# A change to a kernel

A Trainium2 kernel in Tile. Each change is traced through the code before it is run; then its result is given, and at the end why.

## The kernel

This version passes the check below. Parts that the changes do not touch are left out, as marked.

~~~python
import math
from contextlib import ExitStack
import concourse.bass as bass
import concourse.tile as tile
from concourse import mybir
from concourse.bass import ds
from concourse._compat import with_exitstack
F32 = mybir.dt.float32
BF = mybir.dt.bfloat16
I32 = mybir.dt.int32
AF = mybir.ActivationFunctionType
OP = mybir.AluOpType
AX = mybir.AxisListType
# ... lines 14 to 23 stand in the diff
@with_exitstack
def gnn_kernel(ctx: ExitStack, tc: tile.TileContext, x, src, dst, ea, Ws, Wes, a_srcs, a_dsts, a_edges,
               biases, mid_ws, theta_w, phi_w, fc1_w, bn0_g, bn0_b, bn1_g, bn1_b, out, E):
    nc = tc.nc
    N, D = x.shape
    L = Ws.shape[0]
    ED = Wes.shape[1]
    MID = mid_ws.shape[0]
    CE = src.shape[1]
    EP = P * CE
    NB = -(-N // P)
# ... lines 35 to 47 stand in the diff
    nc.gpsimd.iota(iota, pattern=[[1, P]], base=0, channel_multiplier=0, allow_small_or_imprecise_dtypes=True)
    pcol = const.tile([P, 1], F32, name="pcol")
    nc.gpsimd.iota(pcol, pattern=[[0, 1]], base=0, channel_multiplier=1, allow_small_or_imprecise_dtypes=True)
    ident = const.tile([P, P], F32, name="ident")
    nc.vector.tensor_scalar(ident, iota, pcol, None, op0=OP.is_equal)
    onesq = const.tile([P, P], F32, name="onesq")
    nc.vector.memset(onesq, 1.0)
    onec = onesq[:, 0:1]
# ... lines 56 to 58 left out
    nc.vector.tensor_copy(iotab, iota)
    identb = const.tile([P, P], BF, name="identb")
    nc.vector.tensor_copy(identb, ident)
# ... lines 62 to 76 stand in the diff
    neq_d = dram.tile([Q // GQ, P, GQ, P], BF, name="neq_d")
    eqt_d = dram.tile([Q // GQ, P, GQ, P], BF, name="eqt_d")
    table = dram.tile([NT, HW], F32, name="table")
# ... lines 80 to 82 left out
    e0_d = dram.tile([C // G, P, G * P], F32, name="e0_d")
# ... lines 84 to 90 left out
        nc.sync.dma_start(t, bass.AP(tensor=vec.tensor, offset=vec.offset, ap=[[1, vec.shape[-1]], [1, 1]]))
    def regs(row, q0, n, engine, top):
# ... lines 93 to 98 stand in the diff
        return a[:, :, None].to_broadcast([P, n, w])
    def norm_relu(h, xt, pool):
# ... lines 101 to 106 left out
        nc.scalar.activation(m, m, AF.Sqrt, bias=epsc, scale=1.0 / D)
# ... lines 108 to 110 left out
    def to_features(hT, h, psum):
        for t in range(0, NB, 4):
            n = min(4, NB - t)
            ps = psum.tile([P, 4, P], F32, name="tf")
# ... lines 115 to 117 left out
    with tc.tile_pool(name="gat", bufs=1) as gp:
# ... lines 119 to 121 left out
        adE = gp.tile([P, Q], F32, name="adE")
        t0E = gp.tile([P, Q], F32, name="t0E")
        ael = gp.tile([P, C], F32, name="ael")
# ... lines 125 to 151 stand in the diff
            if TAIL:
                nc.vector.memset(xt[:, NF, :], 0.0)
# ... lines 154 to 164 stand in the diff
            nc.sync.dma_start(dsti, dst)
            srcu = sp.tile([P, CE], I32, name="srcu")
# ... lines 167 to 178 left out
            VB = sp.tile([P, 8 * L], F32, name="VB")
            nc.vector.memset(VB, 0.0)
            for k in range(8):
# ... lines 182 to 194 stand in the diff
            nc.vector.tensor_tensor(dstf, dstf, fill, OP.add)
            EC = 64
            for c in range(0, CE, EC):
# ... lines 198 to 200 left out
                ps = pp.tile([P, EC * L], F32, name="aep", bufs=2)
# ... lines 202 to 223 left out
            def halves(v, lo, hi):
                t = sp.tile([P, CE], I32, name="hti")
                nc.vector.tensor_single_scalar(t, v, P - 1, op=OP.bitwise_and)
                nc.vector.tensor_copy(lo, t)
                nc.vector.tensor_single_scalar(t, v, 7, op=OP.arith_shift_right)
                nc.vector.tensor_copy(hi, t)
# ... lines 230 to 235 stand in the diff
            nxf = sp.tile([P, 1], F32, name="nxf")
            nc.vector.memset(nxf, BIG)
# ... lines 238 to 244 left out
            up = pp.tile([P, 512], F32, name="bp", bufs=2)
# ... lines 246 to 250 left out
            with tc.If(unsorted > 0):
                key, slot = dstf, fill
                mask = sp.tile([P, CE], I32, name="mask")
                before = sp.tile([P, P], F32, name="before")
# ... lines 255 to 270 left out
                    tq = pp.tile([P, 512], F32, name="bp", bufs=2)
# ... lines 272 to 294 left out
                for c in range(0, CE, EC):
                    n = min(EC, CE - c)
                    rc = sw.tile([P, EC, R], F32, name="rec", bufs=3)
                    nc.sync.dma_start(rc[:, :n], old[:, c:c + n, :])
                    records(rc[:, :n, :], c, n)
# ... lines 300 to 307 stand in the diff
            nc.tensor.matmul(cp[:, 0, :], upto, nv, start=True, stop=True)
# ... lines 309 to 318 stand in the diff
            nc.vector.tensor_copy(tl, ni)
            be = sp.tile([P, 3, NB], F32, name="be")
            nc.vector.tensor_tensor_scan(be[:, 0, :], onesq[:, :NB], tl, 0.0, OP.mult, OP.add)
# ... lines 322 to 325 left out
            nc.vector.scalar_tensor_tensor(be[:, 2, :], be[:, 1, :], float(-K * P), be[:, 2, :], op0=OP.mult, op1=OP.add)
            bt = sp.tile([NB, 3, P], F32, name="bt")
            tp = pp.tile([P, 512], F32, name="bp", bufs=2)
# ... lines 329 to 334 stand in the diff
            tb = sp.tile([P, Q], F32, name="tb")
            for c in range(0, Q, 512):
                n = min(512, Q - c)
                tp = pp.tile([P, 512], F32, name="bp", bufs=2)
# ... lines 339 to 344 left out
            for r, w in enumerate((HW, L, P, 3 * P)):
                nc.vector.tensor_scalar(tbi[32 * r:32 * r + 1], tb[32 * r:32 * r + 1], float(w), None, op0=OP.mult)
            nc.vector.tensor_scalar(tb128, tb, float(P), None, op0=OP.mult)
            nc.gpsimd.iota(posb, pattern=[[K * P, Q]], base=0, channel_multiplier=K, allow_small_or_imprecise_dtypes=True)
# ... lines 349 to 355 stand in the diff
                n = min(512, Q - c)
                tp = pp.tile([P, 512], F32, name="bp", bufs=2)
                nc.tensor.matmul(tp[:, :n], bt[:, 2, :], tboh[:, c:c + n], start=True, stop=True)
                nc.vector.tensor_tensor(posb[:, c:c + n], posb[:, c:c + n], tp[:, :n], OP.add)
# ... lines 360 to 438 stand in the diff
            nc.vector.tensor_tensor(aeloop, ael5, last_bc(rd, NB, L), OP.mult)
        def heads(l, lp, pp):
            w = lp.tile([P, HW], F32, name="w")
            nc.sync.dma_start(w[:, :D], Ws[l])
            for k, a in ((D, a_dsts), (D + 1, a_srcs)):
# ... lines 444 to 446 left out
                nc.vector.scalar_tensor_tensor(wj, w[:, :D], 1.0, ab, op0=OP.mult, op1=OP.mult,
                                               accum_out=w[:, k:k + 1])
            for t in range(0, NB, 3):
                n = min(3, NB - t)
                ps = pp.tile([P, 3, HW], F32, name="hp")
# ... lines 452 to 455 left out
            nc.vector.tensor_copy(nod[:, 1, :], hb[:, :, D + 1])
            nc.vector.memset(hb[:, :, D:D + 1], 1.0)
            nc.sync.dma_start(table[:NP, :].rearrange("(t q) w -> q t w", q=P), hb)
        def attention(l):
            with tc.tile_pool(name="nod", bufs=1) as lp, tc.tile_pool(name="nodp", bufs=2, space=PSUM) as pp:
                nc.scalar.dma_start(ael, ae_d[l])
                if l:
                    heads(l, lp, pp)
                nc.vector.tensor_tensor(nod[:, 1, :], nod[:, 1, :], aeloop[:, :, l], OP.add)
                for k, to in ((0, adE), (1, t0E)):
                    tp = pp.tile([NB, P], F32, name="ntp")
                    nc.tensor.transpose(tp, nod[:, k, :], ident)
                    nT = lp.tile([NB, P], F32, name="nT", bufs=2)
                    nc.scalar.copy(nT, tp)
                    for c in range(0, Q, 512):
                        n = min(512, Q - c)
                        ps = pp.tile([P, 512], F32, name="ep")
                        nc.tensor.matmul(ps[:, :n], nT, tboh[:, c:c + n], start=True, stop=True)
                        nc.scalar.copy(to[:, c:c + n], ps[:, :n])
                rem = lp.tile([P, Q], F32, name="rem")
# ... lines 476 to 508 stand in the diff
                    nc.vector.tensor_tensor_scan(TS[:, q0 + 1:q0 + 1 + GQ], rst, tm, TS[:, q0:q0 + 1], OP.add, OP.max)
                    u = ep.tile([P, 2, GQ], F32, name="u")
                    nc.vector.tensor_tensor(u[:, 0, :], TS[:, sl], rst, OP.add)
# ... lines 512 to 516 left out
                    cor = ep.tile([P, GQ], F32, name="cor")
                    nc.vector.tensor_tensor(cor, m[:, 0, :], m[:, 1, :], OP.subtract)
# ... lines 519 to 527 stand in the diff
                    nc.vector.tensor_tensor(v, t, last_bc(am[:, :, 0], GQ, K), OP.add)
                    nc.vector.scalar_tensor_tensor(v, v, SLOPE_ATT, v, op0=OP.mult, op1=OP.max)
                    nc.vector.tensor_tensor(v, v, last_bc(am[:, :, 1], GQ, K), OP.subtract)
                    ex = ep.tile([P, GQ, K], F32, name="ex")
                    nc.scalar.activation(ex, v, AF.Exp)
# ... lines 533 to 552 stand in the diff
            bb = lp.tile([P, D], F32, name="bb")
            bc_row(bb, biases[l])
            nc.vector.tensor_tensor(cn, hb[:, :, :D], last_bc(rd, NB, D), OP.mult)
            nc.vector.tensor_tensor(cn, cn, mid_bc(bb, NB, D), OP.add)
        with tc.tile_pool(name="row", bufs=1) as sp, tc.tile_pool(name="roww", bufs=3) as sw, \
                tc.tile_pool(name="rowp", bufs=1, space=PSUM) as pp:
            rows(sp, sw, pp)
            with tc.tile_pool(name="ln1", bufs=1) as lp, tc.tile_pool(name="ln1p", bufs=1, space=PSUM) as p1:
# ... lines 561 to 563 left out
        with tc.tile_pool(name="fo", bufs=1) as lp, tc.tile_pool(name="fp", bufs=2, space=PSUM) as pp:
# ... lines 565 to 568 left out
        for i in range(MID):
            attention(i + 1)
            with tc.tile_pool(name="mid", bufs=1) as lp, tc.tile_pool(name="midw", bufs=2) as lw, \
                    tc.tile_pool(name="midp", bufs=2, space=PSUM) as pp:
# ... lines 573 to 590 left out
                    py = pp.tile([P, 4 * P], F32, name="py")
# ... lines 592 to 597 left out
        with tc.tile_pool(name="res", bufs=1) as lp:
# ... lines 599 to 606 left out
    with tc.tile_pool(name="ec", bufs=1) as gp:
        A = gp.tile([P, NB, D], F32, name="A")
        Af = A.rearrange("p b d -> p (b d)")
        h2 = gp.tile([P, NB, D], F32, name="h2")
        A3 = gp.tile([P, NB, 3, D], BF, name="A3")
        A3f = A3.rearrange("p b k d -> p (b k d)")
# ... lines 613 to 618 left out
        S0, SC0, S1, PAD, MU1, V1, SC1, SH1, T0, T1 = (sc[:, k:k + 1] for k in range(10))
        with tc.tile_pool(name="ecn", bufs=1) as lp, tc.tile_pool(name="ecp", bufs=2, space=PSUM) as pp:
# ... lines 621 to 649 left out
            nc.vector.tensor_tensor(Bt, A, A3[:, :, 0, :], OP.subtract)
            nc.vector.tensor_copy(A3[:, :, 1, :], Bt)
# ... lines 652 to 684 stand in the diff
            nc.vector.reciprocal(T0, T0)
            nc.vector.tensor_tensor(to, T0, gamma, OP.mult)
        scale_of(SC0, S0, bn[:, 0:1])
        npad = float(C * P - E)
        with tc.tile_pool(name="p2", bufs=3) as ep, tc.tile_pool(name="p2p", bufs=4, space=PSUM) as pp:
            nc.vector.tensor_scalar(T1, bn[:, 1:2], 0.0, None, op0=OP.max)
            ps = pp.tile([P, 1], F32, name="padp", bufs=1)
            nc.tensor.matmul(ps, fT, T1, start=True, stop=True)
# ... lines 693 to 699 stand in the diff
                for q in range(G // 4):
                    ps = pp.tile([P, 512], F32, name="eps")
# ... lines 702 to 707 stand in the diff
            nc.vector.tensor_scalar(MU1, MU1, 1.0 / E, None, op0=OP.mult)
            nc.vector.tensor_scalar(T1, MU1, -1.0, None, op0=OP.mult)
# ... lines 710 to 721 left out
            nc.vector.tensor_tensor(SH1, SC1, T1, OP.mult)
            nc.vector.tensor_tensor(SH1, SH1, bn[:, 3:4], OP.add)
# ... lines 724 to 739 stand in the diff
                nc.sync.dma_start(neq, neq_d[i])
# ... lines 741 to 768 stand in the diff
            nc.sync.dma_start(out[:NF * P, :].rearrange("(t q) d -> q t d", q=P), A[:, :NF, :])
            if TAIL:
# ... lines 771 to 774 left out
def kernel(**inputs):
# ... lines 776 to 792 left out
    for name in _INS:
        arrays[f"in_{name}_dram"] = a[name]
        args.append(nc.dram_tensor(f"in_{name}_dram", a[name].shape, _mybir.dt.from_np(a[name].dtype),
                                   kind="ExternalInput").ap())
    args.append(nc.dram_tensor("out_0_dram", a['x'].shape, _mybir.dt.float32, kind="ExternalOutput").ap())
# ... lines 798 to 801 left out
~~~

## The check

Each version is built for the chip and then run in the instruction-level simulator with its race detector on. The run must end, and the outputs must be finite and agree with the reference within bounds. A version can fail by a data race, a semaphore race, a deadlock, NaN or inf, wrong values, a read of memory that it has not written, or a refusal by the build. The simulator fills memory that was never written with NaN and refuses most reads of bytes that still belong to an earlier tile. Tile gives a tile its slot at its first write; tiles of one tag take their slots in the order in which the code first writes them, while other ready work may be reordered; a deadlock over slots is found when the kernel is built. The race detector takes semaphore waits and drains, with what follows from them, as order. Queue order serves between TensorE's matmuls and transposes, except in the row-tile case below; on another engine it does not order a compute instruction's write after an earlier compute instruction's read, whatever the distance. It also counts as data races, when nothing orders them, two engines on one PSUM bank and 32-partition quadrant, reads included; two matmuls from different row tiles of one tiling mode into one bank and quadrant; and two Pool instructions in which different Q7 cores both read or both write the same 16 partitions, the cores being counted from each operand's start partition. A wait on an engine's compute instruction covers its earlier compute instructions. Most reads of SBUF or PSUM bytes last written under another tensor's name are refused, padding included.

## Change 1, to the kernel above

~~~diff
--- before.py
+++ after.py
@@ -14,10 +14,12 @@
 PSUM = bass.MemoryType.PSUM
 DVE = mybir.EngineType.DVE
 ACT = mybir.EngineType.Activation
+PE = mybir.EngineType.PE
 P = 128
-K = 2
+K = 4
 G = 16
 GQ = G // K
+RQ = 16
 R = 8
 BIG = 1.0e30
 ALPHA, THETA, SLOPE_ATT, SLOPE_MID, EPS = 0.2, 0.2, 0.2, 0.01, 1e-5
@@ -35,13 +37,14 @@
     NF, TAIL = N // P, N % P
     Q = ((E + (K - 1) * N) // K + (P - 1) * NB) // P
     Q = -(-Q // GQ) * GQ
+    QM = min(Q, GQ * -(-((2 * E + (K - 1) * N) // (2 * K * P) + NB // 2 + 1) // GQ))
     C = K * Q
     NP = NB * P
     HW = D + 2
     ZROW = NP
     NT = 2 * NP + 1
-    S = (EP + 4) * R
-    assert L == 5 and D == P and K == 2 and ED * 8 == P and CE >= P
+    S = (EP + 2 * K) * R
+    assert L == 5 and D == P and K == 4 and ED * 8 == P and CE >= P
     const = ctx.enter_context(tc.tile_pool(name="const", bufs=1))
     dram = ctx.enter_context(tc.tile_pool(name="dram", bufs=1, space=bass.MemoryType.DRAM))
     iota = const.tile([P, P], F32, name="iota")
@@ -62,15 +65,16 @@
     epsc = const.tile([P, 1], F32, name="epsc")
     nc.vector.memset(epsc, EPS)
     srci = const.tile([P, C], I32, name="srci")
-    va = const.tile([P, C], F32, name="va")
     dl = const.tile([P, Q], F32, name="dl")
     reset = const.tile([P, Q], F32, name="reset")
     tboh = const.tile([NB, Q], F32, name="tboh")
     tbi = const.tile([97, Q], I32, name="tbi")
     deg = const.tile([P, NB], F32, name="deg")
+    padn = const.tile([P, NB], F32, name="padn")
+    more = const.tile([1, 1], I32, name="more")
     outdeg = const.tile([P, NB], F32, name="outdeg")
     aeloop = const.tile([P, NB, L], F32, name="aeloop")
-    rec_d = dram.tile([2 * S // (K * R), K * R], F32, name="rec_d")
+    rec_d = dram.tile([S // R, K * R], F32, name="rec_d")
     lin = [dram.tile([EP, R], F32, name=f"lin{k}") for k in range(2)]
     vd = dram.tile([ED, L], F32, name="vd")
     ae_d = dram.tile([L, P, C], F32, name="ae_d")
@@ -93,6 +97,14 @@
         _, r = nc.values_load_multi_w_load_instructions(
             tbi[32 * row:32 * row + 1, ds(q0, n)], engines=[engine], min_val=0, max_val=top, skip_runtime_bounds_check_because="tile buckets are below NB")
         return r
+    def over(step, do):
+        for q0 in range(0, QM, step):
+            do(q0, min(step, QM - q0))
+        if QM < Q:
+            n = nc.values_load_multi_w_load_instructions(more, min_val=0, max_val=Q, skip_runtime_bounds_check_because="a count of blocks")[1][0]
+            with tc.If(n > 0):
+                for q0 in range(QM, Q, step):
+                    do(q0, min(step, Q - q0))
     def mid_bc(a, n, w):
         return a[:, None, :].to_broadcast([P, n, w])
     def last_bc(a, n, w):
@@ -125,27 +137,26 @@
         TS = gp.tile([P, Q + 1], F32, name="TS")
         nod = gp.tile([P, 2, NB], F32, name="nod")
         R6 = gp.tile([P, Q, 6], BF, name="R6")
-        oneb = gp.tile([P, 1], BF, name="oneb")
-        nc.vector.memset(oneb, 1.0)
         zr = gp.tile([P, HW], F32, name="zr")
         nc.vector.memset(zr, 0.0)
         nc.scalar.dma_start(table[ZROW:ZROW + 1, :], zr[:1])
         nc.scalar.dma_start(btable[ZROW:ZROW + 1, :], zr[:1, :D])
         nc.scalar.dma_start(table[NP + 1:, :].rearrange("(t q) w -> q t w", q=P), mid_bc(zr, NB, HW))
-        slo, shi = (R6.rearrange("p q k -> p (q k)")[:, k * CE:(k + 1) * CE] for k in range(2))
-        posb, vos, tb128 = adE, t0E, TS[:, 1:]
-        def count(to, lo, hi, sw, pp):
+        slo = gp.tile([P, CE], BF, name="slo")
+        shi = gp.tile([P, CE], BF, name="shi")
+        posb, vos, tb128, padq = adE, t0E, TS[:, 1:], R6[:, :, 0]
+        def count(to, lo, hi, sw, pp, c0=0, c1=CE):
             po = pp.tile([P, NB], F32, name="po", bufs=1)
-            for c in range(0, CE, G):
-                n = min(G, CE - c)
+            for c in range(c0, c1, G):
+                n = min(G, c1 - c)
                 ol = sw.tile([P, G, P], BF, name="ol", bufs=2)
                 nc.vector.tensor_tensor(ol[:, :n], mid_bc(iotab, n, P), last_bc(lo[:, c:c + n], n, P), OP.is_equal)
                 oo = sw.tile([P, G, NB], BF, name="oo", bufs=2)
                 nc.vector.tensor_tensor(oo[:, :n], mid_bc(iotab[:, :NB], n, NB), last_bc(hi[:, c:c + n], n, NB), OP.is_equal)
                 for j in range(n):
-                    nc.tensor.matmul(po, ol[:, j, :], oo[:, j, :], start=(c + j == 0), stop=(c + j == CE - 1))
+                    nc.tensor.matmul(po, ol[:, j, :], oo[:, j, :], start=(c + j == c0), stop=(c + j == c1 - 1))
                 yield
-            nc.vector.tensor_copy(to, po)
+            nc.vector.tensor_tensor(to, to, po, OP.add)
         def first(lp, pp):
             xt = hbf[:, :NB * D].rearrange("p (b d) -> p b d", d=D)
             hn = lp.tile([P, NB, D], F32, name="hn")
@@ -154,11 +165,12 @@
             rows_in(xt, x)
             norm_relu(hn, xt, lp)
             to_features(xT, hn, pp)
-        def three(to, v, tmp):
-            nc.vector.tensor_copy(to[:, :, 0], v)
-            nc.vector.tensor_tensor(tmp, v, to[:, :, 0], OP.subtract)
-            nc.vector.tensor_copy(to[:, :, 1], tmp)
-            nc.vector.tensor_tensor(to[:, :, 2], tmp, to[:, :, 1], OP.subtract)
+        def three(to, v, tmp=None):
+            tmp = v if tmp is None else tmp
+            nc.vector.tensor_copy(to[..., 0], v)
+            nc.vector.tensor_tensor(tmp, v, to[..., 0], OP.subtract)
+            nc.vector.tensor_copy(to[..., 1], tmp)
+            nc.vector.tensor_tensor(to[..., 2], tmp, to[..., 1], OP.subtract)
         with tc.tile_pool(name="sort", bufs=1) as sp, tc.tile_pool(name="sortw", bufs=2) as sw, \
                 tc.tile_pool(name="sortp", bufs=1, space=PSUM) as pp:
             dsti = sp.tile([P, CE], I32, name="dsti")
@@ -182,13 +194,16 @@
                 nc.sync.dma_start(VB[ED * k:ED * (k + 1), L * k:L * (k + 1)], vd)
             rf = rec_d.rearrange("a b -> (a b)")
             def records(t, c, n):
-                for o, q in ((0, nc.sync), (S - R, nc.scalar)):
-                    q.dma_start(rf[o:o + EP * R].rearrange("(p w) -> p w", p=P)[:, c * R:(c + n) * R], t.rearrange("p c r -> p (c r)"))
-            tailp = sp.tile([1, 5, R], F32, name="tailp")
+                for k in range(K):
+                    o = k * (S - R)
+                    (nc.scalar if k % 2 else nc.sync).dma_start(rf[o:o + EP * R].rearrange("(p w) -> p w", p=P)[:, c * R:(c + n) * R], t.rearrange("p c r -> p (c r)"))
+            tailp = sp.tile([1, 3 * K, R], F32, name="tailp")
             nc.vector.memset(tailp, 0.0)
             nc.vector.memset(tailp[:, :, 0:2], float(NP))
-            for o, n in ((0, 3), (S - R, 5)):
-                nc.sync.dma_start(rf[o + EP * R:o + (EP + n) * R].rearrange("(a w) -> a w", a=1), tailp[:, :n].rearrange("a c r -> a (c r)"))
+            for k in range(K):
+                o = k * (S - R) + EP * R
+                n = ((k + 1) * (S - R) if k < K - 1 else K * S) - o
+                nc.sync.dma_start(rf[o:o + n].rearrange("(a w) -> a w", a=1), tailp[:, :n // R].rearrange("a c r -> a (c r)"))
             fill, dstf, cum = (xT[:, k * CE:(k + 1) * CE] for k in range(3))
             nc.vector.tensor_copy(dstf, dsti)
             nc.vector.tensor_scalar(fill, dstf, 0.0, float(NP + 1), op0=OP.is_lt, op1=OP.mult)
@@ -230,6 +245,8 @@
             dlo = sp.tile([P, CE], BF, name="dlo")
             dhi = sp.tile([P, CE], BF, name="dhi")
             halves(dsti, dlo, dhi)
+            nc.vector.memset(deg, 0.0)
+            nc.vector.memset(outdeg, 0.0)
             for _ in count(deg, dlo, dhi, sw, pp):
                 pass
             halves(srcu, slo, shi)
@@ -300,8 +317,9 @@
             ni = sp.tile([P, NB], I32, name="ni")
             nv = sp.tile([P, NB], F32, name="nv")
             nc.vector.tensor_scalar(ni, deg, float(K - 1), None, op0=OP.add)
-            nc.vector.tensor_single_scalar(ni, ni, 1, op=OP.arith_shift_right)
+            nc.vector.tensor_single_scalar(ni, ni, K.bit_length() - 1, op=OP.arith_shift_right)
             nc.vector.tensor_copy(nv, ni)
+            nc.vector.scalar_tensor_tensor(padn, nv, float(K), deg, op0=OP.mult, op1=OP.subtract)
             upto = sp.tile([P, P], F32, name="upto")
             nc.vector.tensor_scalar(upto, iota, pcol, None, op0=OP.is_ge)
             cp = pp.tile([P, 3, NB], F32, name="cp")
@@ -309,10 +327,7 @@
             nc.tensor.matmul(cp[:, 1, :], onesq, nv, start=True, stop=True)
             nc.tensor.matmul(cp[:, 2, :], onesq, deg, start=True, stop=True)
             vo = sp.tile([P, NB], F32, name="vo")
-            nc.vector.tensor_copy(ni, deg)
-            nc.vector.tensor_single_scalar(ni, ni, 1, op=OP.bitwise_and)
-            nc.vector.tensor_scalar(vo, ni, -1.0e6, 1.0e6, op0=OP.mult, op1=OP.add)
-            nc.vector.tensor_tensor(vo, vo, cp[:, 0, :], OP.add)
+            nc.vector.tensor_copy(vo, cp[:, 0, :])
             tl = sp.tile([P, NB], F32, name="tl")
             nc.vector.tensor_scalar(ni, cp[:, 1, :], float(P - 1), None, op0=OP.add)
             nc.vector.tensor_single_scalar(ni, ni, 7, op=OP.arith_shift_right)
@@ -329,6 +344,7 @@
             for k in range(3):
                 nc.tensor.transpose(tp[:NB, k * P:(k + 1) * P], be[:, k, :], ident)
             nc.vector.tensor_copy(bt.rearrange("b k p -> b (k p)"), tp[:NB, :3 * P])
+            nc.vector.tensor_scalar(more, be[0:1, 0, NB - 1:NB], float(-QM), 0.0, op0=OP.add, op1=OP.max)
             ge = sp.tile([NB, Q], F32, name="ge")
             nc.gpsimd.iota(ge, pattern=[[1, Q]], base=0, channel_multiplier=0, allow_small_or_imprecise_dtypes=True)
             nc.vector.tensor_scalar(ge, ge, bt[:, 0, 0:1], None, op0=OP.is_ge)
@@ -349,7 +365,10 @@
             qi = sp.tile([P, Q], F32, name="qi")
             nc.gpsimd.iota(qi, pattern=[[P, Q]], base=0, channel_multiplier=0, allow_small_or_imprecise_dtypes=True)
             ov = sp.tile([NB, P], F32, name="ov")
+            op = sp.tile([NB, P], F32, name="op")
             tp = pp.tile([P, 512], F32, name="bp", bufs=2)
+            nc.tensor.transpose(tp[:NB, P:2 * P], padn, ident)
+            nc.vector.tensor_copy(op, tp[:NB, P:2 * P])
             nc.tensor.transpose(tp[:NB, :P], vo, ident)
             nc.vector.scalar_tensor_tensor(ov, bt[:, 1, :], float(P), tp[:NB, :P], op0=OP.mult, op1=OP.add)
             for c in range(0, Q, 512):
@@ -360,79 +379,84 @@
                 tp = pp.tile([P, 512], F32, name="bp", bufs=2)
                 nc.tensor.matmul(tp[:, :n], ov, tboh[:, c:c + n], start=True, stop=True)
                 nc.vector.tensor_tensor(vos[:, c:c + n], tp[:, :n], qi[:, c:c + n], OP.subtract)
+                tp = pp.tile([P, 512], F32, name="bp", bufs=2)
+                nc.tensor.matmul(tp[:, :n], op, tboh[:, c:c + n], start=True, stop=True)
+                nc.scalar.copy(padq[:, c:c + n], tp[:, :n])
         def rows(sp, sw, pp):
-            more = count(outdeg, slo, shi, sw, pp)
             ael5 = sp.tile([P, NB, L], F32, name="ael5")
             nc.vector.memset(ael5, 0.0)
             d5 = ael5.rearrange("p b k -> p (b k)")
-            for q0 in range(0, Q, GQ):
-                sl = slice(q0, q0 + GQ)
-                cm = sw.tile([P, GQ, P], BF, name="cm")
-                nc.vector.tensor_tensor(cm, mid_bc(iota, GQ, P), last_bc(vos[:, sl], GQ, P), OP.is_ge)
-                pn = pp.tile([P, GQ], F32, name="pn")
-                for j in range(GQ):
-                    nc.tensor.matmul(pn[:, j:j + 1], cm[:, j, :], oneb, start=True, stop=True)
-                nf = sw.tile([P, GQ], F32, name="nf")
-                nc.vector.tensor_tensor(nf, posb[:, sl], pn, OP.subtract)
-                ix = sw.tile([P, 2, GQ], I32, name="ix")
-                nc.vector.tensor_scalar(ix[:, 0, :], nf, float(EP), None, op0=OP.min)
-                nc.vector.tensor_single_scalar(ix[:, 1, :], ix[:, 0, :], 1, op=OP.arith_shift_right)
-                nc.vector.tensor_single_scalar(ix[:, 0, :], ix[:, 0, :], 1, op=OP.bitwise_and)
-                rowi = sw.tile([P, GQ], I32, name="rowi")
-                nc.vector.scalar_tensor_tensor(rowi, ix[:, 0, :], float(S // (K * R)), ix[:, 1, :], op0=OP.mult, op1=OP.add)
-                rg = sw.tile([P, GQ, K, R], F32, name="rg", bufs=4)
-                for j in range(GQ):
+            def some(q0, n):
+                sl = slice(q0, q0 + n)
+                cm = sw.tile([P, RQ, P], BF, name="cm")
+                nc.vector.tensor_tensor(cm[:, :n], mid_bc(iota, n, P), last_bc(vos[:, sl], n, P), OP.is_ge)
+                pn = pp.tile([P, RQ], F32, name="pn")
+                for j in range(n):
+                    nc.tensor.matmul(pn[:, j:j + 1], cm[:, j, :], padq[:, q0 + j:q0 + j + 1], start=True, stop=True)
+                nf = sw.tile([P, RQ], F32, name="nf")
+                nc.vector.tensor_tensor(nf[:, :n], posb[:, sl], pn[:, :n], OP.subtract)
+                ix = sw.tile([P, 2, RQ], I32, name="ix")
+                nc.vector.tensor_scalar(ix[:, 0, :n], nf[:, :n], float(EP), None, op0=OP.min)
+                nc.vector.tensor_single_scalar(ix[:, 1, :n], ix[:, 0, :n], K.bit_length() - 1, op=OP.arith_shift_right)
+                nc.vector.tensor_single_scalar(ix[:, 0, :n], ix[:, 0, :n], K - 1, op=OP.bitwise_and)
+                rowi = sw.tile([P, RQ], I32, name="rowi")
+                nc.vector.scalar_tensor_tensor(rowi[:, :n], ix[:, 0, :n], float(S // (K * R)), ix[:, 1, :n], op0=OP.mult, op1=OP.add)
+                rg = sw.tile([P, RQ, K, R], F32, name="rg", bufs=3)
+                for j in range(n):
                     nc.gpsimd.indirect_dma_start(
                         out=rg[:, j, :, :].rearrange("p k r -> p (k r)"), out_offset=None, in_=rec_d,
                         in_offset=bass.IndirectOffsetOnAxis(ap=rowi[:, j:j + 1], axis=0))
-                nc.vector.tensor_tensor(dl[:, sl], rg[:, :, 0, 1], tb128[:, sl], OP.subtract)
-                c0 = K * q0
-                vq = va[:, c0:c0 + G].rearrange("p (q k) -> p q k", k=K)
-                nc.vector.tensor_scalar(vq[:, :, 0], dl[:, sl], float(P), None, op0=OP.is_lt)
-                nc.vector.tensor_tensor(vq[:, :, 1], rg[:, :, 1, 1], rg[:, :, 0, 1], OP.is_equal)
-                nc.vector.tensor_tensor(vq[:, :, 1], vq[:, :, 1], vq[:, :, 0], OP.mult)
-                s = sw.tile([P, GQ, K], F32, name="s")
-                fl = sw.tile([P, GQ], F32, name="fl")
-                nc.vector.scalar_tensor_tensor(fl, rg[:, :, 0, 1], 1.0, vq[:, :, 0], op0=OP.add, op1=OP.mult)
-                nc.vector.scalar_tensor_tensor(s[:, :, 0], rg[:, :, 0, 0], float(-ZROW), vq[:, :, 0], op0=OP.add, op1=OP.mult)
-                nc.vector.scalar_tensor_tensor(s[:, :, 1], rg[:, :, 1, 0], float(-ZROW), fl, op0=OP.add, op1=OP.subtract)
-                nc.vector.tensor_tensor(s[:, :, 1], s[:, :, 1], vq[:, :, 1], OP.mult)
-                nc.vector.tensor_tensor(s[:, :, 1], s[:, :, 1], fl, OP.add)
-                nc.vector.tensor_scalar(srci[:, c0:c0 + G], s.rearrange("p q k -> p (q k)"), float(ZROW), None, op0=OP.add)
-                vs = va[:, c0:c0 + G]
-                ng = sw.tile([P, G], F32, name="ng")
-                nc.vector.tensor_scalar(ng, vs, -1.0, BIG, op0=OP.add, op1=OP.mult)
-                val = sw.tile([P, G, L], F32, name="val")
-                nc.vector.tensor_tensor(val, rg.rearrange("p q k r -> p (q k) r")[:, :, 2:2 + L], last_bc(vs, G, L), OP.mult)
-                aes = sw.tile([P, L, G], F32, name="aes")
-                nc.vector.tensor_tensor(aes.rearrange("p l t -> p t l"), val, last_bc(ng, G, L), OP.add)
-                nc.sync.dma_start(ae_d[:, :, c0:c0 + G].rearrange("l p t -> p l t"), aes)
-                v2 = sw.tile([P, GQ, L], F32, name="v2")
-                vk = val.rearrange("p (q k) l -> p q k l", k=K)
-                nc.vector.tensor_tensor(v2, vk[:, :, 0, :], vk[:, :, 1, :], OP.add)
-                oh = sw.tile([P, GQ, P], BF, name="oh")
-                nc.vector.tensor_tensor(oh, mid_bc(iota, GQ, P), last_bc(dl[:, sl], GQ, P), OP.is_equal)
-                neq = sw.tile([P, GQ, P], BF, name="neqw")
-                nc.scalar.activation(neq, oh, AF.Identity, bias=onec, scale=-1.0)
-                nc.scalar.dma_start(neq_d[q0 // GQ], neq)
-                ohf = sw.tile([P, GQ, P], F32, name="ohf")
-                nc.scalar.copy(ohf, oh)
-                tq = pp.tile([P, GQ, P], BF, name="tq", bufs=2)
-                for j in range(GQ):
-                    nc.tensor.transpose(tq[:, j, :], oh[:, j, :], identb)
-                eqt = sw.tile([P, GQ, P], BF, name="eqtw")
-                nc.scalar.copy(eqt, tq)
-                nc.sync.dma_start(eqt_d[q0 // GQ], eqt)
-                p5 = pp.tile([P, GQ, L], F32, name="p5")
-                for j in range(GQ):
-                    nc.tensor.matmul(p5[:, j, :], ohf[:, j, :], v2[:, j, :], start=True, stop=True)
-                r5 = regs(1, q0, GQ, DVE, (NB - 1) * L)
-                for j in range(GQ):
+                c0, m = K * q0, K * n
+                d0 = rg[:, :n, 0, 1]
+                nc.vector.tensor_tensor(dl[:, sl], d0, tb128[:, sl], OP.subtract)
+                va = sw.tile([P, RQ, K], F32, name="va")
+                vf = va.rearrange("p q k -> p (q k)")[:, :m]
+                nc.vector.tensor_scalar(va[:, :n, 0], dl[:, sl], float(P), None, op0=OP.is_lt)
+                nc.vector.tensor_tensor(va[:, :n, 1:], rg[:, :n, 1:, 1], last_bc(d0, n, K - 1), OP.is_equal)
+                nc.vector.tensor_tensor(va[:, :n, 1:], va[:, :n, 1:], last_bc(va[:, :n, 0], n, K - 1), OP.mult)
+                s = sw.tile([P, RQ, K], F32, name="s")
+                fl = sw.tile([P, RQ, 1], F32, name="fl")
+                nc.vector.scalar_tensor_tensor(fl[:, :n, 0], d0, 1.0, va[:, :n, 0], op0=OP.add, op1=OP.mult)
+                flb = last_bc(fl[:, :n, 0], n, K - 1)
+                nc.vector.scalar_tensor_tensor(s[:, :n, 0], rg[:, :n, 0, 0], float(-ZROW), va[:, :n, 0], op0=OP.add, op1=OP.mult)
+                nc.vector.scalar_tensor_tensor(s[:, :n, 1:], rg[:, :n, 1:, 0], float(-ZROW), flb, op0=OP.add, op1=OP.subtract)
+                nc.vector.tensor_tensor(s[:, :n, 1:], s[:, :n, 1:], va[:, :n, 1:], OP.mult)
+                nc.vector.tensor_tensor(s[:, :n, 1:], s[:, :n, 1:], flb, OP.add)
+                nc.vector.tensor_scalar(srci[:, c0:c0 + m], s.rearrange("p q k -> p (q k)")[:, :m], float(ZROW), None, op0=OP.add)
+                ng = sw.tile([P, RQ * K], F32, name="ng")
+                nc.vector.tensor_scalar(ng[:, :m], vf, -1.0, BIG, op0=OP.add, op1=OP.mult)
+                val = sw.tile([P, RQ * K, L], F32, name="val")
+                nc.vector.tensor_tensor(val[:, :m], rg.rearrange("p q k r -> p (q k) r")[:, :m, 2:2 + L], last_bc(vf, m, L), OP.mult)
+                aes = sw.tile([P, L, RQ * K], F32, name="aes")
+                nc.vector.tensor_tensor(aes[:, :, :m].rearrange("p l t -> p t l"), val[:, :m], last_bc(ng[:, :m], m, L), OP.add)
+                nc.sync.dma_start(ae_d[:, :, c0:c0 + m].rearrange("l p t -> p l t"), aes[:, :, :m])
+                v2 = sw.tile([P, RQ, L], F32, name="v2")
+                nc.vector.tensor_reduce(v2[:, :n], val[:, :m].rearrange("p (q k) l -> p q l k", k=K), AX.X, OP.add)
+                v3 = sw.tile([P, RQ, 3, L], BF, name="v3")
+                three(v3[:, :n].rearrange("p q a l -> p q l a"), v2[:, :n])
+                oh = sw.tile([P, RQ, P], BF, name="oh")
+                nc.vector.tensor_tensor(oh[:, :n], mid_bc(iota, n, P), last_bc(dl[:, sl], n, P), OP.is_equal)
+                neq = sw.tile([P, RQ, P], BF, name="neqw")
+                nc.scalar.activation(neq[:, :n], oh[:, :n], AF.Identity, bias=onec, scale=-1.0)
+                q4 = slice(q0 // GQ, (q0 + n) // GQ)
+                nc.scalar.dma_start(neq_d[q4].rearrange("a p b d -> p a b d"), neq[:, :n].rearrange("p (a b) d -> p a b d", b=GQ))
+                eqt = sw.tile([P, RQ, P], BF, name="eqtw")
+                p5 = pp.tile([P, RQ, 3, L], F32, name="p5")
+                for h in range(0, n, 8):
+                    w = min(8, n - h)
+                    tq = pp.tile([P, 8, P], BF, name="tq", bufs=2)
+                    for j in range(w):
+                        nc.tensor.transpose(tq[:, j, :], oh[:, h + j, :], identb)
+                        nc.tensor.matmul(p5[:, h + j], oh[:, h + j, :], v3[:, h + j], start=True, stop=True)
+                    nc.scalar.copy(eqt[:, h:h + w], tq[:, :w])
+                nc.sync.dma_start(eqt_d[q4].rearrange("a p b d -> p a b d"), eqt[:, :n].rearrange("p (a b) d -> p a b d", b=GQ))
+                s5 = sw.tile([P, RQ, L], F32, name="s5")
+                nc.vector.tensor_reduce(s5[:, :n], p5[:, :n].rearrange("p q a l -> p q l a"), AX.X, OP.add)
+                r5 = regs(1, q0, n, DVE, (NB - 1) * L)
+                for j in range(n):
                     a = d5[:, ds(r5[j], L)]
-                    nc.vector.tensor_tensor(a, a, p5[:, j, :], OP.add)
-                next(more, None)
-            for _ in more:
-                pass
+                    nc.vector.tensor_tensor(a, a, s5[:, j, :], OP.add)
+            over(RQ, some)
             rd = sp.tile([P, NB], F32, name="rd")
             nc.vector.tensor_scalar(rd, deg, 1.0, None, op0=OP.max)
             nc.vector.reciprocal(rd, rd)
@@ -476,33 +500,31 @@
                 three(R6[:, :, 0:3], adE, rem)
                 nc.vector.memset(TS[:, 0:1], -BIG)
             with tc.tile_pool(name="edg", bufs=2) as ep, tc.tile_pool(name="edgp", bufs=2, space=PSUM) as pp:
-                for q0 in range(0, Q, GQ):
+                steps = count(outdeg, slo, shi, ep, pp, CE * l // L, CE * (l + 1) // L)
+                def some(q0, n):
                     c0 = K * q0
                     g = ep.tile([P, G, HW], F32, name="g", bufs=4)
                     for j in range(G):
                         nc.gpsimd.indirect_dma_start(
                             out=g[:, j, :], out_offset=None, in_=table,
                             in_offset=bass.IndirectOffsetOnAxis(ap=srci[:, c0 + j:c0 + j + 1], axis=0))
-                    neq, eqt = [], []
-                    for h in range(0, GQ, 4):
-                        for to, of, name in ((neq, neq_d, "neq"), (eqt, eqt_d, "eqt")):
-                            m4 = ep.tile([P, 4, P], BF, name=name, bufs=6)
-                            nc.sync.dma_start(m4, of[q0 // GQ, :, h:h + 4, :])
-                            to.append(m4)
+                    neq = ep.tile([P, GQ, P], BF, name="neq", bufs=4)
+                    nc.sync.dma_start(neq, neq_d[q0 // GQ])
+                    eqt = ep.tile([P, GQ, P], BF, name="eqt", bufs=4)
+                    nc.sync.dma_start(eqt, eqt_d[q0 // GQ])
                     r = regs(0, q0, GQ, DVE, (NB - 1) * HW)
                     t = ep.tile([P, GQ, K], F32, name="t")
                     tf = t.rearrange("p q k -> p (q k)")
                     nc.vector.tensor_tensor(tf, g[:, :, D + 1], ael[:, c0:c0 + G], OP.add)
                     tk = ep.tile([P, GQ], F32, name="tk")
-                    nc.vector.tensor_tensor(tk, t[:, :, 0], t[:, :, 1], OP.max)
+                    nc.vector.tensor_reduce(tk, t, AX.X, OP.max)
                     tm = ep.tile([P, GQ], F32, name="tm")
-                    for h in range(0, GQ, 4):
-                        z = ep.tile([P, 4, P], F32, name="z", bufs=4)
-                        nc.vector.scalar_tensor_tensor(z, neq[h // 4], -BIG, last_bc(tk[:, h:h + 4], 4, P), op0=OP.mult, op1=OP.add)
-                        xp = pp.tile([P, 4, P], F32, name="xp", bufs=3)
-                        for j in range(4):
-                            nc.tensor.transpose(xp[:, j, :], z[:, j, :], ident)
-                        nc.vector.tensor_reduce(tm[:, h:h + 4], xp, AX.X, OP.max)
+                    z = ep.tile([P, GQ, P], F32, name="z")
+                    nc.vector.scalar_tensor_tensor(z, neq, -BIG, last_bc(tk, GQ, P), op0=OP.mult, op1=OP.add)
+                    xp = pp.tile([P, GQ, P], F32, name="xp", bufs=2)
+                    for j in range(GQ):
+                        nc.tensor.transpose(xp[:, j, :], z[:, j, :], ident)
+                    nc.vector.tensor_reduce(tm, xp, AX.X, OP.max)
                     sl = slice(q0, q0 + GQ)
                     t0, ad, rst = t0E[:, sl], adE[:, sl], reset[:, sl]
                     nc.vector.tensor_tensor(tm, tm, t0, OP.max)
@@ -519,9 +541,9 @@
                     nc.scalar.activation(cor, cor, AF.Exp)
                     tmp = ep.tile([P, GQ], F32, name="tmp")
                     three(R6[:, sl, 3:6], m[:, 1, :], tmp)
-                    me = pp.tile([P, GQ, 6], F32, name="me", bufs=1)
+                    me = pp.tile([P, GQ, 6], F32, name="me", bufs=2)
                     for j in range(GQ):
-                        nc.tensor.matmul(me[:, j, :], eqt[j // 4][:, j % 4, :], R6[:, q0 + j, :], start=True, stop=True)
+                        nc.tensor.matmul(me[:, j, :], eqt[:, j, :], R6[:, q0 + j, :], start=True, stop=True)
                     am = ep.tile([P, GQ, 2], F32, name="am")
                     nc.vector.tensor_reduce(am, me.rearrange("p g (a b) -> p g a b", b=3), AX.X, OP.add)
                     v = ep.tile([P, GQ, K], F32, name="v")
@@ -533,20 +555,22 @@
                     y = ep.tile([P, GQ, D + 1], F32, name="y")
                     for j in range(GQ):
                         nc.scalar.activation(y[:, j, :], g[:, K * j, :D + 1], AF.Identity, bias=zeroc, scale=ex[:, j, 0:1])
-                        nc.vector.scalar_tensor_tensor(y[:, j, :], g[:, K * j + 1, :D + 1], ex[:, j, 1:2], y[:, j, :], op0=OP.mult, op1=OP.add)
-                    oh = []
-                    for h in range(0, GQ, 4):
-                        o4 = ep.tile([P, 4, P], F32, name="oh", bufs=4)
-                        nc.scalar.activation(o4, neq[h // 4], AF.Identity, bias=onec, scale=-1.0)
-                        oh.append(o4)
-                    for k0 in range(0, GQ, 3):
-                        n = min(3, GQ - k0)
-                        op = pp.tile([P, 3, D + 1], F32, name="op", bufs=4)
-                        for j in range(k0, k0 + n):
-                            nc.tensor.matmul(op[:, j - k0, :], oh[j // 4][:, j % 4, :], y[:, j, :], start=True, stop=True)
-                        for j in range(k0, k0 + n):
+                        for k in range(1, K):
+                            nc.vector.scalar_tensor_tensor(y[:, j, :], g[:, K * j + k, :D + 1], ex[:, j, k:k + 1], y[:, j, :], op0=OP.mult, op1=OP.add)
+                    oh = ep.tile([P, GQ, P], F32, name="oh")
+                    nc.scalar.activation(oh, neq, AF.Identity, bias=onec, scale=-1.0)
+                    for h in range(0, GQ, 2):
+                        op = pp.tile([P, 2, D + 1], F32, name="op", bufs=3)
+                        for j in (h, h + 1):
+                            nc.tensor.matmul(op[:, j - h, :], oh[:, j, :], y[:, j, :], start=True, stop=True)
+                        for j in (h, h + 1):
                             a = hbf[:, ds(r[j], D + 1)]
-                            nc.vector.scalar_tensor_tensor(a, a, cor[:, j:j + 1], op[:, j - k0, :], op0=OP.mult, op1=OP.add)
+                            nc.vector.scalar_tensor_tensor(a, a, cor[:, j:j + 1], op[:, j - h, :], op0=OP.mult, op1=OP.add)
+                    if q0 % (5 * GQ) == 0 and q0 < QM:
+                        next(steps, None)
+                over(GQ, some)
+                for _ in steps:
+                    pass
         def output(cn, l, lp):
             rd = lp.tile([P, NB], F32, name="rdo")
             nc.vector.reciprocal(rd, hb[:, :, D])
@@ -652,33 +676,35 @@
             nc.vector.tensor_tensor(A3[:, :, 2, :], Bt, A3[:, :, 1, :], OP.subtract)
             nc.vector.tensor_scalar(Bt, A, -1.0, None, op0=OP.mult)
             nc.sync.dma_start(btable[NP + 1:, :].rearrange("(t q) d -> q t d", q=P), Bt)
-        st0 = gp.tile([P, C // 4], F32, name="st0")
-        with tc.tile_pool(name="p1", bufs=2) as ep, tc.tile_pool(name="p1p", bufs=6, space=PSUM) as pp:
-            for c0 in range(0, C, G):
+        st0 = gp.tile([P, Q], F32, name="st0")
+        with tc.tile_pool(name="p1", bufs=2) as ep, tc.tile_pool(name="p1p", bufs=4, space=PSUM) as pp:
+            nc.vector.memset(st0, 0.0)
+            def some(q0, n):
+                c0 = K * q0
                 g = ep.tile([P, G, D], F32, name="g1", bufs=4)
                 for j in range(G):
                     nc.gpsimd.indirect_dma_start(
                         out=g[:, j, :], out_offset=None, in_=btable,
                         in_offset=bass.IndirectOffsetOnAxis(ap=srci[:, c0 + j:c0 + j + 1], axis=0))
-                r = regs(3, c0 // K, GQ, ACT, (NB - 1) * 3 * P)
-                for q in range(0, G, 4):
-                    if q % 8 == 0:
-                        eqt = ep.tile([P, 4, P], BF, name="eqt1", bufs=6)
-                        nc.sync.dma_start(eqt, eqt_d[c0 // G, :, q // K:q // K + 4, :])
-                    ps = pp.tile([P, 4, P], F32, name="xps")
-                    for j in (0, 2):
-                        ac = ep.tile([P, 3, D], BF, name="ac", bufs=6)
-                        nc.scalar.copy(ac.rearrange("p k d -> p (k d)"), A3f[:, ds(r[(q + j) // K], 3 * D)])
-                        for k in range(3):
-                            nc.tensor.matmul(ps[:, j:j + 2, :], ac[:, k, :], mid_bc(eqt[:, (q % 8 + j) // K, :], K, P), start=(k == 0), stop=False)
-                        for i in (j, j + 1):
-                            nc.tensor.matmul(ps[:, i, :], g[:, q + i, :], ident, start=False, stop=(i > j))
-                    xs = ep.tile([P, 4, P], F32, name="xs", bufs=8)
-                    nc.vector.tensor_copy(xs, ps)
-                    sq = ep.tile([P, 4, P], F32, name="sq")
-                    i = (c0 + q) // 4
-                    nc.scalar.activation(sq, ps, AF.Square, accum_out=st0[:, i:i + 1])
-                    nc.sync.dma_start(e0_d[c0 // G, :, q * P:(q + 4) * P], xs.rearrange("p a b -> p (a b)"))
+                r = regs(3, q0, GQ, PE, (NB - 1) * 3 * P)
+                eqt = ep.tile([P, GQ, P], BF, name="eqt1", bufs=4)
+                nc.sync.dma_start(eqt, eqt_d[q0 // GQ])
+                ar = pp.tile([P, GQ, D], F32, name="ar", bufs=2)
+                for j in range(GQ):
+                    for k in range(3):
+                        nc.tensor.matmul(ar[:, j, :], eqt[:, j, :], A3f[:, ds(r[j] + k * D, D)], start=(k == 0), stop=(k == 2))
+                xs = ep.tile([P, G, P], F32, name="xs", bufs=3)
+                for j in range(GQ):
+                    xe = ep.tile([P, K, D], F32, name="xe", bufs=4)
+                    nc.vector.tensor_tensor(xe, g[:, K * j:K * j + K, :], mid_bc(ar[:, j, :], K, D), OP.add)
+                    ps = pp.tile([P, K, P], F32, name="xps")
+                    for k in range(K):
+                        nc.tensor.transpose(ps[:, k, :], xe[:, k, :], ident)
+                    nc.vector.tensor_copy(xs[:, K * j:K * j + K, :], ps)
+                    sq = ep.tile([P, K, P], F32, name="sq")
+                    nc.scalar.activation(sq, ps, AF.Square, accum_out=st0[:, q0 + j:q0 + j + 1])
+                nc.sync.dma_start(e0_d[c0 // G], xs.rearrange("p a b -> p (a b)"))
+            over(GQ, some)
         nc.vector.tensor_reduce(S0, st0, AX.X, OP.add)
         def scale_of(to, s, gamma):
             nc.scalar.activation(T0, s, AF.Sqrt, bias=epsc, scale=1.0 / E)
@@ -693,7 +719,10 @@
             nc.vector.tensor_copy(PAD, ps)
             NS = C // 4
             st = ep.tile([P, NS * 2, 3], F32, name="st", bufs=1)
-            for i in range(C // G):
+            nc.vector.memset(st, 0.0)
+            nc.vector.tensor_scalar(st[:, 2 * K * QM // 4:, 1], st[:, 2 * K * QM // 4:, 1], PAD, None, op0=OP.add)
+            def some(q0, n):
+                i = q0 // GQ
                 xs = ep.tile([P, G * P], F32, name="x2")
                 nc.sync.dma_start(xs, e0_d[i])
                 nc.scalar.activation(xs, xs, AF.Relu, bias=bn[:, 1:2], scale=SC0)
@@ -702,6 +731,7 @@
                     nc.tensor.matmul(ps, fT, xs[:, q * 512:(q + 1) * 512], start=True, stop=True)
                     k = (i * (G // 4) + q) * 2
                     nc.vector.bn_stats(st[:, k:k + 2, :].rearrange("p a b -> p (a b)"), ps)
+            over(GQ, some)
             nc.vector.tensor_reduce(S1, st[:, :, 1], AX.X, OP.add)
             nc.vector.tensor_scalar(T0, PAD, -npad, None, op0=OP.mult)
             nc.vector.scalar_tensor_tensor(MU1, S1, 256.0, T0, op0=OP.mult, op1=OP.add)
@@ -724,16 +754,20 @@
         nc.vector.memset(A, 0.0)
         fs = gp.tile([P, D], F32, name="fs")
         shr = gp.tile([P, D], F32, name="shr")
+        padr = gp.tile([P, D], F32, name="padr")
+        nc.vector.scalar_tensor_tensor(T0, PAD, SC1, SH1, op0=OP.mult, op1=OP.add)
+        nc.vector.tensor_scalar(T0, T0, 0.0, None, op0=OP.max)
         with tc.tile_pool(name="p4w", bufs=1, space=PSUM) as pp:
-            tw = pp.tile([P, 2, D], F32, name="tw")
-            for k, v in enumerate((SC1, SH1)):
+            tw = pp.tile([P, 3, D], F32, name="tw")
+            for k, v in enumerate((SC1, SH1, T0)):
                 nc.tensor.transpose(tw[:, k, :], v.to_broadcast([P, P]), ident)
             nc.vector.tensor_tensor(fs, fT, tw[:, 0, :], OP.mult)
             nc.vector.tensor_copy(shr, tw[:, 1, :])
+            nc.vector.tensor_copy(padr, tw[:, 2, :])
         with tc.tile_pool(name="p4", bufs=3) as ep, tc.tile_pool(name="p4p", bufs=4, space=PSUM) as pp:
-            for i in range(C // G):
-                c0 = i * G
-                r = regs(2, c0 // K, GQ, DVE, (NB - 1) * P)
+            def some(q0, n):
+                i = q0 // GQ
+                r = regs(2, q0, GQ, DVE, (NB - 1) * P)
                 es = ep.tile([P, G, P], F32, name="e4")
                 nc.sync.dma_start(es.rearrange("p a b -> p (a b)"), e0_d[i])
                 neq = ep.tile([P, GQ, P], BF, name="neq4")
@@ -741,28 +775,32 @@
                 nc.scalar.activation(es, es, AF.Relu, bias=bn[:, 1:2], scale=SC0)
                 oh = ep.tile([P, GQ, P], F32, name="oh4", bufs=2)
                 nc.scalar.activation(oh, neq, AF.Identity, bias=onec, scale=-1.0)
-                rt = ep.tile([P, G, P], F32, name="rt", bufs=2)
-                for q in range(0, G, 4):
-                    ps = pp.tile([P, 4, P], F32, name="rps")
-                    for j in range(4):
-                        nc.tensor.matmul(ps[:, j, :], es[:, q + j, :], fs, start=True, stop=True)
-                    nc.vector.tensor_tensor(rt[:, q:q + 4, :], ps, mid_bc(shr, 4, P), OP.add)
+                rt = ep.tile([P, GQ, K, P], F32, name="rt", bufs=2)
+                for q in range(GQ):
+                    ps = pp.tile([P, K, P], F32, name="rps")
+                    for k in range(K):
+                        nc.tensor.matmul(ps[:, k, :], es[:, K * q + k, :], fs, start=True, stop=True)
+                    nc.vector.tensor_tensor(rt[:, q], ps, mid_bc(shr, K, P), OP.add)
                 nc.scalar.activation(rt, rt, AF.Relu)
-                for q in range(0, GQ, 4):
-                    po = pp.tile([P, 4, P], F32, name="pos")
-                    for k in range(q, q + 4):
-                        j = K * k
-                        nc.vector.scalar_tensor_tensor(rt[:, j, :], rt[:, j + 1, :], va[:, c0 + j + 1:c0 + j + 2], rt[:, j, :], op0=OP.mult, op1=OP.add)
-                        nc.tensor.matmul(po[:, k - q, :], oh[:, k, :], rt[:, j, :], start=True, stop=True)
-                    for k in range(q, q + 4):
-                        a = Af[:, ds(r[k], D)]
-                        nc.vector.tensor_tensor(a, a, po[:, k - q, :], OP.add)
+                r2 = ep.tile([P, GQ, K // 2, P], F32, name="r2", bufs=2)
+                nc.vector.tensor_tensor(r2, rt[:, :, :K // 2, :], rt[:, :, K // 2:, :], OP.add)
+                po = pp.tile([P, GQ, P], F32, name="pos")
+                for q in range(GQ):
+                    for k in range(K // 2):
+                        nc.tensor.matmul(po[:, q, :], oh[:, q, :], r2[:, q, k, :], start=(k == 0), stop=(k == K // 2 - 1))
+                for q in range(GQ):
+                    a = Af[:, ds(r[q], D)]
+                    nc.vector.tensor_tensor(a, a, po[:, q, :], OP.add)
+            over(GQ, some)
         with tc.tile_pool(name="fin", bufs=1) as lp:
             x1 = lp.tile([P, NB, D], F32, name="x1")
             nc.sync.dma_start(x1, x1_d)
             rd = lp.tile([P, NB], F32, name="rdf")
             nc.vector.tensor_scalar(rd, deg, 1.0, None, op0=OP.max)
             nc.vector.reciprocal(rd, rd)
+            pa = lp.tile([P, NB, D], F32, name="pa")
+            nc.vector.tensor_tensor(pa, mid_bc(padr, NB, D), last_bc(padn, NB, D), OP.mult)
+            nc.vector.tensor_tensor(A, A, pa, OP.subtract)
             nc.vector.tensor_tensor(A, A, last_bc(rd, NB, D), OP.mult)
             nc.vector.tensor_tensor(A, A, h2, OP.add)
             nc.vector.scalar_tensor_tensor(A, A, 0.0, x1, op0=OP.max, op1=OP.add)
~~~

### Trace

1. Hunks, in order.
- Constants: `K` 2→4, `GQ` 8→4, `RQ = 16`, new bound `QM`, `S = (EP + 8) * R`.
- Const pool: `va` removed, `padn` and `more` added; `rec_d` is `[S//R, 32]`.
- `over`: blocks below `QM` always run, blocks `QM..Q` run under `tc.If(n > 0)`.
- `slo`, `shi` get own tiles; `padq = R6[:, :, 0]`; `count` takes a range and adds into `to`.
- `records`, `tailp`: four shifted copies. `deg`, `outdeg` cleared.
- `padn`, `vo`, `more`, `op`, `padq` computed in the sort pool.
- `rows`: 16-block steps; writes `srci`, `dl`, `ae_d`, `neq_d`, `eqt_d`; PSUM `pn`, `p5`, `tq`.
- `attention`: PSUM `xp`, `me`, `op`, `po`; the `outdeg` count moves here.
- `p1`: new `ar` with PE registers, `st0` cleared. `p2`: `st` preset. `p4`, `fin`: pad correction.

2. Does `rec_d` get fully written and rightly indexed? It holds 4S elements. Copy k starts at `k * (S - R)`. Row `k*S/32 + i` starts at kS + 32i = k(S−R) + (4i+k)R, which is record 4i+k of copy k. Tails: for k<3, n = (S−R) − EP·R = 7R; for k=3, n = 4S − 3(S−R) − EP·R = 11R. `tailp` has 12 records, so both fit, and copies and tails tile the tensor with no gap. The largest index is `min(nf, EP)`: EP gives copy 0, records EP..EP+3; EP−1 gives copy 3, records EP−1..EP+2. Both lie in written bytes.

3. Is the position arithmetic right? `padn = 4*nv - deg`, with `nv = (deg+3)>>2`: deg 5 gives nv 2, pad 3; deg 0 gives 0. `cm[p', j, p]` is 1 once row p lies past node p's predecessor p', and `matmul(pn[:, j:j+1], cm[:, j, :], padq[...])` sums the pads of those nodes. Values 0..3 are exact in bf16. `padq` is written for all Q columns by `nc.scalar.copy(padq[:, c:c + n], tp[:, :n])` in the sort pool. `three(R6[:, :, 0:3], ...)` overwrites it only in `attention`, under the same tile, where Tile tracks the write after the reads.

4. PSUM banks, 8 available. `rowp`: `pn` 1, `p5` 16·3·5·4 = 960 B, 1, `tq` 8·128·2 = 2048 B × 2; total 4, one fewer than before since `po` left. `edgp`: `xp` 2048 B × 2, `me` 2, `op` 2·129·4 = 1032 B × 3, `po` 1; total 8, exactly full. `p1p`: `ar` 2 + `xps` 4 = 6. `p4p`: `rps` 4 + `pos` 4 = 8. No pool overflows.

5. Do accumulation groups share a bank? The Trainium skill, "PSUM — Partial Sum Buffer", states that a first matmul clears the written-bits of the whole bank and leaves the data. `ar[:, 0]` runs k=0,1,2 to its end before `ar[:, 1]` starts, so the clear meets a finished sum; `pos` does the same with k=0,1. The long `po` group of `count` is interleaved with other matmuls, but `po` is its own tile and bank. Its ranges `CE*l//5 .. CE*(l+1)//5` cover 0..CE if l runs 0..4, with `start=(c + j == c0)`, and `nc.vector.memset(outdeg, 0.0)` precedes the adds.

6. `p1` orientation. `matmul(ar[:, j, :], eqt[:, j, :], A3f[...])` gives [edge row, feature]; `g` has that layout; the transpose gives [feature, edge] for `e0_d`. A pad slot gathers row `ZROW + d + 1`, which holds −A, so the sum is about 0. The offset peaks at (NB−1)·384 + 256 + 128 = NB·384, the width of `A3f`. The Trainium skill does not say whether a moving operand may take a register offset; the question stays open as a possible refusal. VectorE and ScalarE both read `ps`; Tile serialises two engines on one bank within a tile.

7. `p2` and `p4`. Each step of 4 blocks fills 8 rows of `st`, so block `QM` starts at row 2·QM = `2 * K * QM // 4`. The preset mean `PAD` makes `S1*256 - npad*PAD` cancel skipped blocks. The variance lines 710 to 721 are left out. In `p4` every pad slot of a valid row adds `relu(PAD*SC1 + SH1)`, which is `padr`; `fin` subtracts `padr * padn` per node. `st0` is cleared before its full reduce. These two memsets show which whole-width reads were provided for.

8. Does the `If` run? `more = max(be[0, 0, NB-1] - QM, 0)`, used blocks less `QM`. `QM` allows 1.5 pads a node, half a block of tail for each bucket, plus 1, rounded up to 4. `Q` allows 3 pads a node and a full tail, so Q − QM ≈ 0.875·NB − 1 > 0 for all but tiny N. Example N = 2048, E = 32768: Q = (9728 + 2032)//128 = 91 → 92; QM = 71680//1024 + 8 + 1 = 79 → 80. The mean use is 70 + 8 = 78, below 80. The shapes are not printed, but by construction `QM` lies above the mean, so the branch is most likely skipped.

9. Which whole-width reads follow a skipped branch? `srci`, `neq_d`, `eqt_d`, `e0_d` are read inside `some` only, for the same blocks that wrote them. `adE`, `t0E`, `tbi`, `tboh` are written for all Q outside `over`. `ae_d` differs. Its printed writer is `nc.sync.dma_start(ae_d[:, :, c0:c0 + m]..., aes[:, :, :m])` inside `rows.some`, covering columns 0..4·QM−1 when the branch is skipped. Its reader is unchanged and unconditional: `nc.scalar.dma_start(ael, ae_d[l])`, all C = 4·Q columns. In the example, columns 320..367 of every partition are never written. Before the change the loop ran to Q and wrote every column. The diff adds no clear of `ae_d`, and no printed line writes it elsewhere.

10. Following that read: the simulator fills unwritten memory with NaN, so the first `attention(0)` DMA carries 128 × 48 NaN values from `ae_d[0]` into `ael`. Compute reads only `ael[:, c0:c0 + G]` for blocks that ran, so the NaN does not reach `out`; it does turn up on the way, at the DMA, on every schedule, five times.

11. Remaining places. `va` is now local to `rows`, and `p4` no longer names it. The slice `st[:, 2*QM:, 1]` is empty only if QM = Q, which step 8 makes unlikely. Each `tq`, `xe`, `op` slot is read before its tag wraps, so no slot cycle forms. The SBUF total needs N and CE and cannot be formed.

12. Weighing. Indexing, bank counts and groups close. Build-time risks (register offset on TensorE, 16 register loads, SBUF room) are possible but not shown by the printed lines. The unconditional read of `ae_d[l]` past column 4·QM is certain whenever the branch is skipped, which is the likely case, and it comes first at run time. The forecast is a stop on NaN from unwritten DRAM at that DMA; a report as an unwritten read ranks second, and a pass needs the branch taken or the copy tolerated.

Verdict before the run: it produces NaN or inf (chance of passing: 30 in 100).

### Result

The version produced NaN or inf.

~~~text
NonfiniteError: ae_d_90 has 20480 nan elements, 8.403361344537815%
~~~

## Trying a fix

Steps 9 and 10 name it: the full-width load `nc.scalar.dma_start(ael, ae_d[l])` after a skipped branch. The message's 20480 is 128 × 160 unwritten columns; 8.4034% makes one layer 128 × 1904, so Q = 476 and QM = 436. The load must follow the same condition.

~~~diff
--- before.py
+++ after.py
@@ -483,5 +483,5 @@
         def attention(l):
             with tc.tile_pool(name="nod", bufs=1) as lp, tc.tile_pool(name="nodp", bufs=2, space=PSUM) as pp:
-                nc.scalar.dma_start(ael, ae_d[l])
+                nc.scalar.dma_start(ael[:, :K * QM], ae_d[l, :, :K * QM])
                 if l:
                     heads(l, lp, pp)
@@ -504,4 +504,6 @@
                 def some(q0, n):
                     c0 = K * q0
+                    if q0 == QM:
+                        nc.scalar.dma_start(ael[:, K * QM:], ae_d[l, :, K * QM:])
                     g = ep.tile([P, G, HW], F32, name="g", bufs=4)
                     for j in range(G):
~~~

The unconditional load now stops at column 1744, which `rows` always writes. The other 160 columns load in the first block of the conditional part, under the same count that governs their writer. No tile or bank is added. The new DMA inside the `If` resembles the conditional block loads. The main risk is a second fault in left-out code or later phases, such as the variance lines, the PE register offsets or a whole-width read not printed. Chance of passing: 80 in 100.

The patched version passed the check.

The pass confirms that the read of unwritten `ae_d` columns was the fault and that nothing hidden behind it fails this check; the patched version was not run on a chip. The patch cures the fault: the unwritten columns are no longer read when the branch is skipped. It gives up the early load of the tail, which now waits for block `QM` inside the `If`. The skipped branch leaves that new load unproven. A fill of the tail of `ae_d` beforehand was another place to mend.

## Why change 1 failed

The deciding rule is the check's: memory that was never written holds NaN, and a DMA that reads it from an F32 DRAM tensor, as from `ae_d` here, stops the run even where nothing computes with the values. Before the change `for q0 in range(0, Q, GQ)` wrote every column, so the same whole-width load was safe.

Only the checker objects: in the printed lines compute reads `ael[:, c0:c0 + G]` only for blocks that ran, so the unwritten columns would go unused on a chip.

The trace in hindsight. Step 9 decided it, and its reading of `ae_d` holds. Step 4's "total 4, one fewer than before" for `rowp` recounts right. Step 9's "`adE`, `t0E`, `tbi`, `tboh` are written for all Q" leaned on left-out lines for `tboh` and for the `tb` from which the printed write of `tbi` takes its values; step 7 says itself that the variance lines are left out. Step 8's example shapes are not those of the run, whose gap is 40 blocks and 160 columns; the skip that it called likely is confirmed. Step 10's "five times" counts the reads in the code: this run stopped at the first that was reported. The build accepted the TensorE register offset, the 16 register loads, the eight-bank pools and the SBUF total; the patched version keeps them all.

To carry over. When a loop's tail moves under `tc.If`, list every tensor that the loop writes and check each reader outside the branch, bulk DMA loads included. A reader that reaches the tail must be cut to the always-written range, placed under the same condition, or preceded by a fill.
